# A change to a kernel

A Trainium2 kernel in raw Bass. Each change is traced through the code before it is run; then its result is given, and at the end why.

## The kernel

This version passes the check below. Parts that the changes do not touch are left out, as marked.

~~~python
import concourse.bass as bass
from concourse import mybir
from contextlib import ExitStack
F32 = mybir.dt.float32
F32R = mybir.dt.float32r
BF16 = mybir.dt.bfloat16
I32 = mybir.dt.int32
U32 = mybir.dt.uint32
ALU = mybir.AluOpType
ACT = mybir.ActivationFunctionType
AX = mybir.AxisListType
P = 128
# ... lines 13 to 19 left out
class Signal:
    def __init__(self, sem, steps=1, credit=0):
        self.sem, self.steps, self.credit = sem, steps, credit
# ... lines 23 to 30 left out
class DmaSignal:
    def __init__(self, sems, per_turn, credit=0):
        self.sems, self.per_turn, self.credit = sems, per_turn, credit
# ... lines 34 to 40 left out
class Chain:
    def __init__(self, eng, sem, links, r=None, p=0, times=2):
        self.eng, self.sem, self.links, self.count = eng, sem, links, 0
        self.r, self.p, self.times = r, p, times
    def mark(self, ins):
        self.count += 1
        ins.then_inc(self.sem, 1)
        return self.count
    def wait(self, count=None):
        self.eng.wait_ge(self.sem, self.value(self.count if count is None else count))
# ... lines 51 to 56 left out
def hold(eng, sem, value):
    eng.wait_ge(sem, value)
    eng.sem_inc(hold.counts[eng.engine], 1)
# ... lines 60 to 67 left out
def lm_block(nc, tokens, emb, w_qT, w_kT, w_v, pos_encT, ln_w, ln_b, in_wT, conv_w, conv_b, dt_bias, A_log,
             D_skip, norm_w, out_wT, w_router, w1, w2, bias, out, slots_dram):
    N_TILES = tokens.shape[1]
    T = N_TILES * P
    VOCAB, DM = emb.shape
    KD = DM // P
    L = 2 * P
    NB = T // L
    PAIRS = NB // 2
    DI = out_wT.shape[0]
    NH = dt_bias.shape[1]
    HD = DI // NH
    KI = DI // P
    NS = P
    CC = DI + 2 * NS
    MC = CC // P
    TAPS = conv_w.shape[2]
    NE = w_router.shape[2]
    FF = w1.shape[1]
    KF = FF // P
    CAP = 2 * T // NE
    NSLOT = NE * CAP
    JS = CAP // P
    GW = 4 * P
    NG = CAP // GW
# ... lines 93 to 99 stand in the diff
        def sem(name):
            return ctx.enter_context(nc.semaphore(name))
        def signal(name, steps=1, credit=0):
            return Signal(sem(name), steps, credit)
        def dma_signal(name, per_turn, credit=0):
            return DmaSignal([sem(f"{name}{p}") for p in range(2)], per_turn, credit)
# ... lines 106 to 110 left out
        W_IN = KD * in_wT.shape[1]
        staged = w_raw[:, :, :].rearrange("p w n -> p (w n)")
        w_in = staged[:, 0:W_IN].rearrange("p (k n) -> p k n", k=KD)
        wqk_in = staged[:, W_IN:W_IN + 2 * KD * DM].rearrange("p (s k n) -> p s k n", s=2, k=KD)
# ... lines 115 to 117 left out
        below = fb("below", [P, P])
# ... lines 119 to 121 left out
        e_iota = fb("e_iota", [P, NE])
        tok_all = fb("tok_all", [P, N_TILES + 4], I32)
        tok_neg = fb("tok_neg", [P, N_TILES], I32)
        below_r = fb("below_r", [P, P], F32R)
        wqk = fb("wqk", [P, KD, DM])
        wv = fb("wv", [P, KD, DM])
        w_in_hi = fb("w_in_hi", [P, KD, in_wT.shape[1]], F32R)
        w_in_lo = fb("w_in_lo", [P, KD, in_wT.shape[1]], F32R)
        w_dt = fb("w_dt", [P, KD, NH])
        w_out = fb("w_out", [P, KI, DM])
        posT = fb("posT", [P, KD, L])
        lnw = fb("lnw", [P, KD])
        lnb = fb("lnb", [P, KD])
        cw = fb("cw", [P, MC, TAPS])
        cb = fb("cb", [P, MC])
        nw = fb("nw", [P, KI])
        dtb = fb("dtb", [P, NH])
        alog = fb("alog", [P, NH])
        neg_a = fb("neg_a", [P, NH])
        dskip = fb("dskip", [P, NH])
        wr = fb("wr", [P, KD, NE])
        bias_b = fb("bias_b", [P, DM])
# ... lines 144 to 180 left out
        dty = pair("dty", [P, KD, NH]); dtn = pair("dtn", [P, KD, NH]); dtw = pair("dtw", [P, KD, NH])
        dts = pair("dts", [P, KD, NH]); dtq = pair("dtq", [P, KD, NH]); dtp = pair("dtp", [P, KD, NH])
        dt_ = pair("dt_", [P, KD, NH]); a_ = pair("a_", [P, KD, NH])
        a_hi = pair("a_hi", [P, KD, NH], F32R); a_lo = pair("a_lo", [P, KD, NH], F32R)
        ea = pair("ea", [P, NH]); edec = pair("edec", [P, NH])
# ... lines 186 to 188 left out
        lmax = pair("lmax", [P, KD]); lg = pair("lg", [P, KD, NE]); le = pair("le", [P, KD, NE])
        lsum = pair("lsum", [P, KD]); linv = pair("linv", [P, KD])
        top = pair("top", [P, KD, 8]); topi = pair("topi", [P, KD, 8], U32); topf = pair("topf", [P, KD, 2])
        oh = pair("oh", [P, KD, 2, NE]); ohs = pair("ohs", [P, KD, NE], BF16); ohp = pair("ohp", [P, KD, 2, NE])
# ... lines 193 to 196 left out
        eb = lambda name, shape, dt=F32: sb(name, shape, dt, second)
        w_hi = [eb(f"w_hi{q}", [P, 2, KD * FF], F32R) for q in range(2)]
        w_lo = [eb(f"w_lo{q}", [P, 2, KD * FF], F32R) for q in range(2)]
        xe = [eb(f"xe{q}", [P, JS, ROW]) for q in range(2)]
        xe_hi = [eb(f"xe_hi{g}", [P, KD, GW], F32R) for g in range(2)]
        xe_lo = [eb(f"xe_lo{g}", [P, KD, GW], F32R) for g in range(2)]
        hf = [eb(f"hf{g}", [P, GW]) for g in range(2)]
# ... lines 204 to 209 stand in the diff
        w_slot = [eb(f"w_slot{q}", [P, JS]) for q in range(2)]
        tok_slot = [eb(f"tok_slot{q}", [P, JS], I32) for q in range(2)]
# ... lines 212 to 223 stand in the diff
        s_nega = sem("s_nega")
        s_wqk = sem("s_wqk")
        s_template = sem("s_template")
        s_fill = sem("s_fill")
        s_dump = sem("s_dump")
# ... lines 229 to 254 left out
        nm2_ready = signal("nm2_ready"); v2_ready = signal("v2_ready"); hb_ready = signal("hb_ready")
        hb_stored = dma_signal("hb_stored", 16, 16)
# ... lines 257 to 269 left out
        xe_loaded = [dma_signal(f"xe{half_}_loaded", 16) for half_ in range(NG)]
        slot_info = sem("slot_info")
        xeT_psum = sem("xeT_psum")
        x_half = sem("x_half")
        xe_split = sem("xe_split")
        h_psum = sem("h_psum")
        hf_ready = sem("hf_ready")
        hhi_ready = sem("hhi_ready")
        hlo_ready = sem("hlo_ready")
# ... lines 279 to 284 stand in the diff
        def run_experts(loop, turn):
            with loop(1, NE // 2) as r:
                turn(r, False)
            turn(NE // 2, True)
        def bc(ap, shape):
            return ap.to_broadcast(shape)
        GROUPS = (2, 0, 1)
        XBC_BANK, Z_BANK, SEG_BANK = (2, 0, 3), (2, 0), (1, 3, 0, 2)
        CHOICES = KD * NE
        XS_BANK, YD_BANK, YT_BANK = (2, 1), (1, 0), (3, 1)
        PER_TURN = 2 * NG * KF
# ... lines 296 to 326 stand in the diff
            sp.wait_ge(w_in_split, 2)
            sp.wait_ge(s_wqk, 1)
            sp.dma_start(w_raw[:, 0, :].rearrange("p (k f) -> p k f", k=KD),
                         w1[0:DM, :].rearrange("(k p) f -> p k f", p=P)).then_inc(w_loaded, 16)
            sp.dma_start(w_raw[:, 1, :].rearrange("p (k f) -> p k f", k=KF),
                         w2[0:FF, :].rearrange("(k p) f -> p k f", p=P)).then_inc(w_loaded, 16)
            with sp.Fori(1, PAIRS + 1) as reg:
                r = Turn(reg)
                for p in range(2):
                    sp.wait_ge(hb_ready[p], hb_ready.now(r, p))
                    sp.dma_start(out[bass.ds(r.value(2 * L, p * L - 2 * L), L), :]
                                 .rearrange("(k p) n -> p k n", p=P), hb[p][:, :, :]).then_inc(hb_stored[p], 16)
            for p in range(2):
                sp.wait_ge(scattered[p], 64 * PAIRS)
                sp.wait_ge(hb_stored[p], 16 * (PAIRS + 1))
            sp.wait_ge(s_dump, 16)
            sp.wait_ge(part_done, 1)
            def load_weights(e):
                sp.wait_ge(w1_split, e)
                sp.wait_ge(w2_split, e)
                sp.dma_start(w_raw[:, 0, :].rearrange("p (k f) -> p k f", k=KD),
                             w1[bass.ds(e * DM, DM), :].rearrange("(k p) f -> p k f", p=P)).then_inc(w_loaded, 16)
                sp.dma_start(w_raw[:, 1, :].rearrange("p (k f) -> p k f", k=KF),
                             w2[bass.ds(e * FF, FF), :].rearrange("(k p) f -> p k f", p=P)).then_inc(w_loaded, 16)
# ... lines 351 to 357 left out
            with sp.Fori(1, NE // 2) as r:
                for q in range(2):
                    e = r * 2 + (q - 1)
                    load_weights(e)
                    sp.wait_ge(xeT_psum, e * NG)
                    sp.wait_ge(slot_info, e)
                    load_slots(e + 1, q)
            load_weights(NE - 1)
            sp.wait_ge(added, 16 * NE * JS)
            sp.wait_ge(expert_added, 2 + NE)
        @block.gpsimd
        def _(pool):
# ... lines 370 to 382 left out
            g.affine_select(out=below[:, :], in_=below[:, :], compare_op=ALU.is_gt, fill=0.0, base=0,
                            pattern=[[-1, P]], channel_multiplier=1)
            g.affine_select(out=before_b[:, :], in_=before_b[:, :], compare_op=ALU.is_gt, fill=0.0, base=0,
                            pattern=[[1, P]], channel_multiplier=-1)
            g.iota(e_iota[:, :], pattern=[[1, NE]], base=0, channel_multiplier=0,
                   allow_small_or_imprecise_dtypes=True)
            g.iota(tok_iota[:, :], pattern=[[P, KD]], base=0, channel_multiplier=1).then_inc(s_masks, 1)
            g.iota(zero_row[:, C_TOK:C_TOK + 1].bitcast(I32), pattern=[[0, 1]], base=T,
                   channel_multiplier=1).then_inc(s_template, 1)
            def take_tokens(p, col):
                g.tensor_copy(idx[p][:, :], tok_all[:, bass.ds(col, KD)]).then_inc(idx_ready[p], 1)
            def gather(p):
                for c in range(KD):
                    g.indirect_dma_start(xg[p][:, c, :], None, emb,
                                         bass.IndirectOffsetOnAxis(ap=idx[p][:, c:c + 1], axis=0))\
# ... lines 398 to 401 left out
            for p in range(2):
                pool.wait_ge(idx_ready[p], p + 1)
                gather(p)
            for p in range(2):
                pool.sem_inc(hb_stored[p], hb_stored.credit)
# ... lines 407 to 413 stand in the diff
                take_tokens(p, r.value(2 * KD, KD * p))
                hold(pool, idx_ready[p], idx_ready.now(r, p))
                gather(p)
            def norm_roots(r, p):
# ... lines 418 to 421 left out
                hold(pool, lnr_ready[p], lnr_ready.now(r, p))
                g.tensor_tensor(shift[p][:, :, :], lnr[p][:, :, :], bc(lnm[p][:, :].unsqueeze(1), [P, 2, KD]), ALU.mult)
                g.tensor_scalar(hu_s[p][:, :], lnr[p][:, 0, :], 1.0, 1.0, ALU.mult, ALU.add).then_inc(hu_coef[p], 1)
            def segment_inputs(r, p, c):
                pool.wait_ge(a_ready[p], a_ready.now(r, p))
                for part, a_part in ((seg_hi, a_hi), (seg_lo, a_lo)):
                    ins = g.tensor_tensor(part[p][:, c, :, :], bc(tri[:, :].unsqueeze(1), [P, NH, P]),
                                          bc(a_part[p][:, c, :].unsqueeze(2).bitcast(F32), [P, NH, P]), ALU.mult)
                ins.then_inc(seg_in[p], 1)
            def decayed_x(r, p):
                pool.wait_ge(edec_ready[p], edec_ready.now(r, p))
                pool.wait_ge(xdt_ready[p], xdt_ready.now(r, p, 1))
                g.tensor_tensor(xdec[p][:, :].rearrange("p (h d) -> p h d", h=NH),
                                xdt[p][:, 0, :].rearrange("p (h d) -> p h d", h=NH),
                                bc(edec[p][:, :].unsqueeze(2), [P, NH, HD]), ALU.mult).then_inc(xdec_ready[p], 1)
            def skip_x(r, p, c):
                pool.wait_ge(xs_ready[p], xs_ready.now(r, p, c + 1))
                g.tensor_tensor(xs[p][:, c, :].rearrange("p (h d) -> p h d", h=NH),
                                xs[p][:, c, :].rearrange("p (h d) -> p h d", h=NH),
                                bc(dskip[:, :].unsqueeze(2), [P, NH, HD]), ALU.mult).then_inc(skip_ready[p], 1)
# ... lines 442 to 444 left out
            def second_root(r, p):
# ... lines 446 to 448 left out
                g.tensor_tensor(nm2[p][:, :], lm2[p][:, :], lr2[p][:, :], ALU.mult).then_inc(nm2_ready[p], 1)
            def with_bias(r, p):
                pool.wait_ge(hb_stored[p], hb_stored.before(r, p))
                pool.wait_ge(h2_ready[p], h2_ready.now(r, p))
                g.tensor_tensor(hb[p][:, :, :], h2[p][:, :, :], bc(bias_b[:, :].unsqueeze(1), [P, KD, DM]),
                                ALU.add).then_inc(hb_ready[p], 1)
            def describe_rows(t, p):
                hold(pool, tok_next[p], tok_next.now(t, p, 0))
                hold(pool, ohs_ready[p], ohs_ready.now(t, p))
                g.tensor_copy(rows[p][:, :, C_TOK].bitcast(I32), tok_iota[:, :])
                g.tensor_copy(rows[p][:, :, C_E0], topf[p][:, :, 0])
                g.tensor_tensor(rows[p][:, :, C_W0:C_W0 + 2], top[p][:, :, 0:2],
                                bc(linv[p][:, :].unsqueeze(2), [P, KD, 2]), ALU.mult).then_inc(row_info[p], 1)
                g.tensor_tensor(tok_iota[:, :], tok_iota[:, :], tok_step[:, :], ALU.add).then_inc(tok_next[p], 1)
            def scatter_rows(t, p):
                pool.wait_ge(s_fill, 16)
                hold(pool, row_info[p], row_info.now(t, p))
                hold(pool, slot_ready[p], slot_ready.now(t, p))
                for c in range(KD):
                    for k in range(2):
                        g.indirect_dma_start(
                            slots_dram, bass.IndirectOffsetOnAxis(ap=slot[p][:, 2 * c + k:2 * c + k + 1], axis=0),
                            rows[p][:, c, :], None, bounds_check=NSLOT - 1, oob_is_err=False)\
                            .then_inc(scattered[p], 16)
            def free_rows(t, p):
                pool.wait_ge(scattered[p], scattered.now(t, p))
# ... lines 475 to 480 stand in the diff
                    norm_roots(f, p)
                if b:
                    skip_x(b, q, 0)
                    skip_x(b, q, 1)
# ... lines 485 to 488 left out
                    scatter_rows(t, p)
                if b:
                    gated_root(b, q)
                if f:
# ... lines 493 to 498 stand in the diff
                if f:
                    segment_inputs(f, p, 1)
            run_batches(g.Fori, half, PAIRS)
# ... lines 502 to 508 stand in the diff
                for j in range(JS):
                    if j % 2 == 0:
                        hold(pool, ye_ready, n * (JS // 2) + (2 + j // 2 + 1 - JS // 2))
                    g.indirect_dma_start(out, bass.IndirectOffsetOnAxis(ap=tok_slot[q][:, j:j + 1], axis=0),
# ... lines 513 to 529 stand in the diff
            def flat(t):
                return t.rearrange("p a b -> p (a b)")
            def query_side(r, p):
                act.wait_ge(tT_psum[p], tT_psum.now(r, p))
                copy(flat(tT[p][:, :, :]), bank[p][1][:, :], tT_ready[p])
            def score_exps(r, p):
                act.wait_ge(nmax_ready[p], nmax_ready.now(r, p))
                for c in range(KD):
                    ins = sc.activation(probs[p][:, c, :], bank[p][3][:, c * L:(c + 1) * L], ACT.Exp,
                                        bias=nmax[p][:, c:c + 1], accum_out=rsum[p][:, c:c + 1])
                ins.then_inc(probs_ready[p], 1)
            def normed(r, p):
                act.wait_ge(hu_coef[p], hu_coef.now(r, p))
                for c in range(KD):
                    ins = sc.activation(hn[p][:, c, :], bank[p][0][:, c * DM:(c + 1) * DM], ACT.Identity,
                                        scale=lnr[p][:, 1, c:c + 1], bias=shift[p][:, 1, c:c + 1])
                ins.then_inc(hn_ready[p], 1)
            def norm_2(t, p):
                act.wait_ge(nm2_ready[p], nm2_ready.now(t, p))
                act.wait_ge(rows_free[p], rows_free.before(t, p))
                for c in range(KD):
                    ins = sc.activation(rows[p][:, c, 0:DM], h2[p][:, c, :], ACT.Identity,
                                        scale=lr2[p][:, c:c + 1], bias=nm2[p][:, c:c + 1])
# ... lines 553 to 618 left out
            def half(p, f, b, t, nf):
# ... lines 620 to 670 left out
            act.sem_inc(hhi_ready, H_BANKS)
            def high_weights(n, q, m):
                if m == 0:
                    act.wait_ge(w_loaded, n * 32)
                    act.wait_ge(y_psum, n * (2 * NG))
# ... lines 676 to 678 left out
            def experts(r, last):
                for g in range(2 * NG):
                    for m in range(KF):
                        i = KF * g + m
                        act.wait_ge(h_psum, r * PER_TURN + (i + 1 - PER_TURN))
                        act.wait_ge(hlo_ready, r * PER_TURN + (i + 1 - PER_TURN))
                        sc.activation(hf[m % 2][:, :], h_bank[i % H_BANKS][:, :], ACT.Gelu_apprx_tanh)\
                            .then_inc(hf_ready, 1)
                        sc.activation(h_hi[:, m, :], h_bank[i % H_BANKS][:, :], ACT.Gelu_apprx_tanh)\
                            .then_inc(hhi_ready, 1)
                        if g % NG == NG - 1 and not (last and g // NG):
                            high_weights(r * 2 + g // NG, 1 - g // NG, m)
# ... lines 691 to 694 left out
        def _(dve):
# ... lines 696 to 698 left out
            def heads(t):
                return t.rearrange("p (h d) -> p h d", h=NH)
            prep = Chain(dve, s_prep, 0)
            dve.wait_ge(s_tok, 16)
            prep.mark(vc.tensor_scalar(tok_neg[:, :], tok_all[:, 0:N_TILES], 0.0, float(VOCAB), ALU.is_lt, ALU.mult))
            prep.wait()
            prep.mark(vc.tensor_tensor(tok_neg[:, :], tok_neg[:, :], tok_all[:, 0:N_TILES], ALU.add))
            prep.wait()
            vc.tensor_scalar(tok_all[:, 0:N_TILES], tok_neg[:, :], 0.0, float(VOCAB - 1), ALU.max, ALU.min)\
# ... lines 708 to 730 stand in the diff
            def half(p, f, b, t, nf):
                front = Chain(dve, front_chain, FRONT_LINKS, f, p)
                back = Chain(dve, back_chain, BACK_LINKS, b, 1 - p)
                routing = Chain(dve, routing_chain, ROUTING_LINKS, t, p)
                def norm_stats(ch, p, src, st6, mean_var):
                    for c in range(KD):
                        last = ch.mark(vc.bn_stats(st6[:, c, :], src[:, c, :]))
                    hold(dve, ch.sem, ch.value(last))
                    for c in range(KD):
                        last = ch.mark(vc.bn_aggr(mean_var[:, c, :], st6[:, c, :]))
                    ch.wait()
# ... lines 742 to 745 left out
                def scale_v(r, p):
                    dve.wait_ge(probs_ready[p], probs_ready.now(r, p))
                    front.mark(vc.reciprocal(rinv[p][:, :], rsum[p][:, :]))
                    front.wait()
                    dve.wait_ge(v_psum[p], v_psum.now(r, p))
                    vc.tensor_tensor(v[p][:, :, :], bank[p][2][:, :].rearrange("p (c d) -> p c d", c=KD),
                                     bc(rinv[p][:, :].unsqueeze(2), [P, KD, DM]), ALU.mult).then_inc(v_ready[p], 1)
# ... lines 753 to 763 left out
                def dt_in(r, p):
                    dve.wait_ge(dt_psum[p], dt_psum.now(r, p))
                    vc.tensor_tensor(dty[p][:, :, :], bank[p][1][:, 0:KD * NH].rearrange("p (c h) -> p c h", c=KD),
                                     bc(dtb[:, :].unsqueeze(1), [P, KD, NH]), ALU.add).then_inc(dty_ready[p], 1)
                def softplus(r, p, n):
# ... lines 769 to 773 left out
                    elif n <= terms + 8:
                        front.wait(softplus.last)
# ... lines 776 to 802 left out
                def conv(r, p, i):
# ... lines 804 to 806 left out
                    for back in range(1, TAPS):
                        for h in range(2):
                            m = 2 * j + h
                            if done[h]:
                                front.wait(done[h])
# ... lines 812 to 823 left out
                def mask_scores(r, p):
                    dve.wait_ge(bs_ready[p], bs_ready.now(r, p))
                    vc.tensor_tensor(gm[p][:, :, :], bank[p][3][:, P:3 * P].rearrange("p (c l) -> p c l", c=KD),
                                     bc(tri[:, :].unsqueeze(1), [P, KD, P]), ALU.mult).then_inc(gm_ready[p], 1)
                def times_dt(r, p, c):
                    dve.wait_ge(xs_ready[p], xs_ready.now(r, p, c + 1))
                    vc.tensor_tensor(heads(xdt[p][:, c, :]), heads(bank[p][XS_BANK[c]][:, :]),
                                     bc(dt_[p][:, c, :].unsqueeze(2), [P, NH, HD]), ALU.mult).then_inc(xdt_ready[p], 1)
                def decay_scores(r, p, c):
# ... lines 833 to 835 left out
                    vc.tensor_tensor(seg[p][:, c, :, :], seg[p][:, c, :, :], bc(gm[p][:, c, :].unsqueeze(1), [P, NH, P]),
                                     ALU.mult).then_inc(m_ready[c][p], 1)
                def gated(r, p, c, last):
                    dve.wait_ge(sz_ready[p], sz_ready.now(r, p, c + 1))
                    back.wait(last)
                    vc.tensor_tensor(y[p][:, c, :], y[p][:, c, :], sz[p][:, c, :], ALU.mult).then_inc(y_ready[p], 1)
# ... lines 842 to 850 left out
                def second_y(r, p):
                    back.wait(carried_y.last)
                    dve.wait_ge(skip_ready[p], skip_ready.now(r, p, 2))
                    back.mark(vc.tensor_tensor(y[p][:, 1, :], y[p][:, 1, :], xs[p][:, 1, :], ALU.add))
                    back.wait()
# ... lines 856 to 862 left out
                def residual(r, p):
# ... lines 864 to 875 left out
                    vc.tensor_scalar(lv2[p][:, :], mv2[p][:, :, 1], EPS, None, ALU.add).then_inc(lv2_ready[p], 1)
                    own.close()
                def router_in(t, p):
# ... lines 879 to 881 left out
                    routing.wait()
                    vc.tensor_tensor(lg[p][:, :, :], logits, bc(lmax[p][:, :].unsqueeze(2), [P, KD, NE]), ALU.add)\
                        .then_inc(lg_ready[p], 1)
                def router_top(t, p):
                    dve.wait_ge(le_ready[p], le_ready.now(t, p))
                    summed = routing.mark(vc.tensor_reduce(lsum[p][:, :], le[p][:, :, :], AX.X, ALU.add))
                    for c in range(KD):
                        last = routing.mark(vc.max(top[p][:, c, :], le[p][:, c, :]))
                    routing.wait(summed)
                    routing.mark(vc.reciprocal(linv[p][:, :], lsum[p][:, :]))
                    hold(dve, routing.sem, routing.value(last))
                    for c in range(KD):
                        routing.mark(vc.max_index(topi[p][:, c, :], top[p][:, c, :], le[p][:, c, :]))
                    routing.wait()
                    routing.mark(vc.tensor_copy(topf[p][:, :, :], topi[p][:, :, 0:2]))
                    routing.wait()
# ... lines 898 to 900 left out
                    routing.wait()
                    vc.tensor_tensor(ohs[p][:, :, :], oh[p][:, :, 0, :], oh[p][:, :, 1, :], ALU.add)\
                        .then_inc(ohs_ready[p], 1)
                def slots_of(t, p):
                    dve.wait_ge(pos_psum[p], pos_psum.now(t, p))
                    dve.wait_ge(slot_ready[p], slot_ready.before(t, p))
                    vc.tensor_tensor(ohp[p][:, :, :, :], oh[p][:, :, :, :],
                                     bc(bank[p][3][:, CHOICES:CHOICES + KD * NE].rearrange("p (c e) -> p c e", c=KD)
                                        .unsqueeze(2), [P, KD, 2, NE]), ALU.mult).then_inc(pos_taken[p], 1)
# ... lines 910 to 912 left out
                    routing.wait(summed)
# ... lines 914 to 916 left out
                    routing.wait(kept)
# ... lines 918 to 920 left out
                    routing.wait(placed)
                    vc.tensor_scalar(slot[p][:, :], sl[p][:, :], float(NSLOT), None, ALU.add).then_inc(slot_ready[p], 1)
                def count_choices(p):
                    for c in range(KD):
                        routing.mark(vc.tensor_tensor(oh_sum[:, :], oh_sum[:, :], ohs[p][:, c, :], ALU.add))
                        routing.wait()
# ... lines 927 to 978 left out
            dve.sem_inc(xe_split, 1)
            dve.sem_inc(hlo_ready, 2)
            dve.sem_inc(ye_ready, 2)
            prep.mark(vc.memset(e_now[:, :], 0.0))
            prep.wait()
            for m in range(CHUNKS // 2):
                dve.wait_ge(w_high, m + 1)
                at = slice(m * CHUNK, (m + 1) * CHUNK)
# ... lines 987 to 992 left out
            def experts(r, last):
                def slot_infos(e, q):
                    ch = Chain(dve, moe_chain_sem, MOE_LINKS, e, q)
                    for loaded in xe_loaded:
                        dve.wait_ge(loaded[q], loaded.now(e, q))
                    dve.wait_ge(expert_added, e.value(2, q - 1))
                    vc.tensor_tensor(wd[q][:, :], xe[q][:, :, C_W0], xe[q][:, :, C_W0 + 1], ALU.subtract)
                    ch.mark(vc.tensor_scalar(is_first[q][:, :], xe[q][:, :, C_E0], e_now[:, :], None, ALU.is_equal))
                    ch.wait()
                    ch.mark(vc.tensor_tensor(wd[q][:, :], wd[q][:, :], is_first[q][:, :], ALU.mult))
                    ch.wait()
                    vc.tensor_tensor(w_slot[q][:, :], wd[q][:, :], xe[q][:, :, C_W0 + 1], ALU.add)
                    vc.tensor_scalar(e_now[:, :], e_now[:, :], 1.0, None, ALU.add)
                    ch.mark(vc.tensor_copy(tok_slot[q][:, :], xe[q][:, :, C_TOK].bitcast(I32)))
                    hold(dve, ch.sem, ch.value(ch.count))
                    dve.sem_inc(slot_info, 1)
                    ch.close()
                def split_x(g):
                    dve.wait_ge(xeT_psum, r * (2 * NG) + (g + 1 - 2 * NG))
                    for k in range(KD):
                        vc.tensor_copy(xe_hi[g % 2][:, k, :], x_bank[k][:, :]).then_inc(x_half, 1)
                    for k in range(KD):
                        dve.wait_ge(x_half, r * (2 * NG * KD) + (g * KD + k + 1 - 2 * NG * KD))
                        ins = vc.tensor_tensor(xe_lo[g % 2][:, k, :], x_bank[k][:, :], xe_hi[g % 2][:, k, :].bitcast(F32),
                                               ALU.subtract)
                    ins.then_inc(xe_split, 1)
                def split_h(g):
                    for m in range(KF):
                        i = KF * g + m
# ... lines 1022 to 1027 stand in the diff
                        if half == NG - 1 and not (last and q):
                            low_weights(r * 2 + q, 1 - q, b, (w1_split, w2_split)[b])
                        j = 4 * half + 2 * b
                        dve.wait_ge(y_psum, r * (4 * NG) + (Y0 + 2 * g + b + 1 - 4 * NG))
                        vc.tensor_tensor(ye[q][:, j:j + 2, :], y_bank[b][:, :].rearrange("p (j d) -> p j d", j=2),
                                         bc(w_slot[q][:, j:j + 2].unsqueeze(2), [P, 2, DM]), ALU.mult)\
                            .then_inc(ye_ready, 1)
                if last is None:
                    split_x(0)
                    slot_infos(Turn(1), 0)
                    low_weights(1, 0, 1, w2_split)
                    return
                for g in range(2 * NG):
# ... lines 1041 to 1047 stand in the diff
                        slot_infos(Turn(r, 1), 0)
            experts(1, None)
            run_experts(vc.Fori, experts)
# ... lines 1051 to 1057 stand in the diff
                    ins = te.matmul(bank[0][0][:, m * DM:(m + 1) * DM], wqk_in[:, 0, k, m * P:(m + 1) * P],
                                    wqk_in[:, 1, k, :], start=(k == 0), stop=(k == KD - 1))
            ins.then_inc(s_wqk, 1)
            def transposes(p, b, srcs):
                for n, src in enumerate(srcs):
                    ins = te.transpose(bank[p][b][:, n * P:(n + 1) * P], src, ident[:, :])
# ... lines 1064 to 1068 left out
            def half(p, f, b, t, nf):
# ... lines 1070 to 1076 left out
                def values(r, p):
                    for c in range(KD):
                        for k in range(KD):
                            ins = te.matmul(bank[p][2][:, c * DM:(c + 1) * DM], xT[p][:, k, c * P:(c + 1) * P],
                                            wv[:, k, :], start=(k == 0), stop=(k == KD - 1))
# ... lines 1082 to 1109 left out
                def project_dt(r, p):
                    pe.wait_ge(w_in_split, 2)
# ... lines 1112 to 1148 left out
                def segment_sums(r, p, i):
                    c, half = i // 2, i % 2
# ... lines 1151 to 1178 left out
                def own_chunk(r, p, c):
# ... lines 1180 to 1183 left out
                    for h in range(NH):
# ... lines 1185 to 1187 left out
                def from_state(r, p):
                    pe.wait_ge(st_ready[p], st_ready.now(r, p))
                    pe.wait_ge(decay_ready[p], decay_ready.now(r, p))
                    te.matmul(bank[p][2][:, :], xc[p][:, KI + 1, P:2 * P], st[p][:, :], start=True, stop=True)\
                        .then_inc(yo_psum[p], 1)
                def to_yT(r, p, c):
                    pe.wait_ge(y_ready[p], y_ready.now(r, p, c + 1))
# ... lines 1195 to 1200 stand in the diff
                            ins = te.matmul(bank[p][0][:, c * DM:(c + 1) * DM], yT[p][:, c, k, :], w_out[:, k, :],
                                            start=(k == 0), stop=(k == KI - 1))
                    ins.then_inc(out_psum[p], 1)
                def to_v2T(t, p):
                    pe.wait_ge(v2_ready[p], v2_ready.now(t, p))
# ... lines 1206 to 1209 left out
                def route(t, p):
                    pe.wait_ge(v2T_ready[p], v2T_ready.now(t, p))
                    for c in range(KD):
                        for k in range(KD):
                            ins = te.matmul(bank[p][3][:, c * NE:(c + 1) * NE], v2T[p][:, k, c * P:(c + 1) * P],
                                            wr[:, k, :], start=(k == 0), stop=(k == KD - 1))
                    ins.then_inc(logit_psum[p], 1)
                def choices_before(t, p):
                    pe.wait_ge(ohs_ready[p], ohs_ready.now(t, p))
                    for c in range(KD):
                        dst = bank[p][3][:, CHOICES + c * NE:CHOICES + (c + 1) * NE]
                        te.matmul(dst, before_b[:, :], ohs[p][:, c, :], start=True, stop=False)
                        for cc in range(c):
                            te.matmul(dst, ones_b[:, :], ohs[p][:, cc, :], start=False, stop=False)
# ... lines 1224 to 1272 left out
                if b:
                    to_yT(b, q, 1)
                if f:
                    project_channels(f, p, 2)
                if b:
# ... lines 1278 to 1283 stand in the diff
            def three(out_, hi, lo, rhi, rlo, first_, last_):
                te.matmul(out_, hi, rhi, start=first_, stop=False)
                te.matmul(out_, hi, rlo, start=False, stop=False)
                return te.matmul(out_, lo, rhi, start=False, stop=last_)
            def experts(r, last):
                def turn_x(g):
                    q, half_ = g // NG % 2, g % NG
                    loaded = xe_loaded[half_]
                    pe.wait_ge(loaded[q], loaded.now(Turn(r, g // (2 * NG)), q))
                    pe.wait_ge(xe_split, r * (2 * NG) + (1 + g - 2 * NG))
                    for k in range(KD):
                        for j in range(4):
                            ins = te.transpose(x_bank[k][:, j * P:(j + 1) * P],
                                               xe[q][:, 4 * half_ + j, k * P:(k + 1) * P], ident[:, :])
                    ins.then_inc(xeT_psum, 1)
                def first_product(g):
                    q = g // NG
                    pe.wait_ge(w1_split, r * 2 + (q - 1))
                    pe.wait_ge(xe_split, r * (2 * NG) + (2 + g - 2 * NG))
                    for m in range(KF):
                        i = KF * g + m
                        pe.wait_ge(hhi_ready, r * PER_TURN + (i + 1 - PER_TURN))
                        for k in range(KD):
                            at = slice(k * FF + m * P, k * FF + (m + 1) * P)
# ... lines 1308 to 1313 stand in the diff
                    for b in range(2):
                        pe.wait_ge(ye_ready, r * (4 * NG) + (2 * g + b + 1 - 4 * NG))
                        for j in (2 * b, 2 * b + 1):
                            dst = y_bank[b][:, (j % 2) * DM:(j % 2 + 1) * DM]
                            for m in range(KF):
                                if j == 0:
                                    pe.wait_ge(hlo_ready, r * PER_TURN + (2 + KF * g + m + 1 - PER_TURN))
                                at = slice(m * DM, (m + 1) * DM)
                                ins = three(dst, h_hi[:, m, j * P:(j + 1) * P], h_lo[:, m, j * P:(j + 1) * P],
                                            w_hi[q][:, 1, at], w_lo[q][:, 1, at], m == 0, m == KF - 1)
                        ins.then_inc(y_psum, 1)
                if last is None:
                    turn_x(0)
                    return
                for g in range(2 * NG):
# ... lines 1329 to 1335 stand in the diff
           L0_attn_in_proj_w, L0_attn_conv_w, L0_attn_conv_b, L0_attn_dt_bias, L0_attn_A_log, L0_attn_D,
           L0_attn_norm_w, L0_attn_out_proj_w, L0_ffn_w_router, L0_ffn_w1, L0_ffn_w2, L0_ffn_bias):
    import numpy as np
    import concourse.bacc as bacc
    from concourse.bass_utils import run_bass_kernel_spmd
# ... lines 1341 to 1349 left out
    laid_out = {
        "tokens": by_lane(x.reshape(-1)),
        "emb": A(L0_tok_emb),
        "w_qT": A(L0_tok_w_q).T, "w_kT": A(L0_tok_w_k).T, "w_v": A(L0_tok_w_v),
        "pos_encT": by_lane(A(L0_tok_pos_enc)[:length].T),
        "ln_w": by_lane(L0_attn_ln_w), "ln_b": by_lane(L0_attn_ln_b),
        "in_wT": A(L0_attn_in_proj_w).T,
        "conv_w": by_lane(L0_attn_conv_w), "conv_b": by_lane(L0_attn_conv_b),
        "dt_bias": A(L0_attn_dt_bias)[None], "A_log": A(L0_attn_A_log)[None], "D_skip": A(L0_attn_D)[None],
# ... lines 1359 to 1374 left out
~~~

## The check

Each version is built for the chip and then run in the instruction-level simulator with its race detector on. The run must end, and the outputs must be finite and agree with the reference within bounds. A version can fail by a data race, a semaphore race, a deadlock, NaN or inf, wrong values, a read of memory that it has not written, or a refusal by the build. The simulator fills memory that was never written with NaN and refuses most reads of bytes that still belong to an earlier tile.

## Change 1, to the kernel above

~~~diff
--- before.py
+++ after.py
@@ -93,7 +93,7 @@
     ROW = slots_dram.shape[1]
     C_W0, C_E0, C_TOK = DM, DM + 2, DM + 3
     assert (L, KD, MC, NS, TAPS) == (256, 2, 6, 128, 4) and NH * P == 1024 and NE == 8 and HD * NH == 4 * P
-    FRONT_LINKS, BACK_LINKS, RESIDUAL_LINKS, ROUTING_LINKS, MOE_LINKS, N_EARLY, N_LOADS = 29, 4, 4, 14, 3, 4, 12
+    FRONT_LINKS, BACK_LINKS, RESIDUAL_LINKS, ROUTING_LINKS, MOE_LINKS, N_EARLY, N_SMALL = 29, 4, 4, 14, 3, 2, 10
     with ExitStack() as ctx:
         def sb(name, shape, dt=F32, c=ctx):
             return c.enter_context(nc.sbuf_tensor(name, shape, dt))
@@ -204,6 +204,7 @@
         h_hi = eb("h_hi", [P, KF, GW], F32R)
         h_lo = eb("h_lo", [P, KF, GW], F32R)
         ye = [eb(f"ye{q}", [P, JS, DM]) for q in range(2)]
+        base = eb("base", [P, JS, DM])
         e_now = eb("e_now", [P, 1])
         is_first = [eb(f"is_first{q}", [P, JS]) for q in range(2)]
         wd = [eb(f"wd{q}", [P, JS]) for q in range(2)]
@@ -212,12 +213,17 @@
         second.close()
         bank = [[ctx.enter_context(nc.psum_tensor(f"bank{p}{i}", [P, 512], F32)) for i in range(4)]
                 for p in range(2)]
+        s_qk = sem("s_qk")
         s_early = sem("s_early")
-        s_consts = sem("s_consts")
+        s_small = sem("s_small")
+        s_win = sem("s_win")
+        s_wout = sem("s_wout")
+        w_out_ready = sem("w_out_ready")
         w_in_split = sem("w_in_split")
         s_tok = sem("s_tok")
         hold.counts = {nc.vector.engine: sem("dve_held"), nc.gpsimd.engine: sem("pool_held")}
         s_clamped = sem("s_clamped")
+        s_below = sem("s_below")
         s_masks = sem("s_masks")
         s_mask0 = sem("s_mask0")
         s_prep = sem("s_prep")
@@ -279,6 +285,7 @@
         y_psum = sem("y_psum")
         ye_ready = sem("ye_ready")
         added = sem("added")
+        fetched = sem("fetched")
         expert_added = sem("expert_added")
         H_BANKS, Y0, CHUNKS = 4, 4 * NG, KF
         CHUNK = 2 * KD * FF // CHUNKS
@@ -296,31 +303,20 @@
         h_bank = bank[0]
         x_bank = bank[1][0:2]
         y_bank = bank[1][2:4]
+        LAST_BANKS = (y_bank[0], y_bank[1], x_bank[0], x_bank[1])
         block = ctx.enter_context(nc.Block())
         @block.sync
         def _(sp):
             sp.dma_start(tok_all[:, 0:N_TILES], tokens).then_inc(s_tok, 16)
-            early = [
-                (wqk_in[:, 0, :, :], w_qT.rearrange("(k p) n -> p k n", p=P)),
-                (wqk_in[:, 1, :, :], w_kT.rearrange("(k p) n -> p k n", p=P)),
-                (posT[:, :, :], pos_encT),
-                (wv[:, :, :], w_v.rearrange("(k p) n -> p k n", p=P)),
-            ]
-            loads = [
-                (w_in[:, :, :], in_wT.rearrange("(k p) n -> p k n", p=P)),
-                (w_out[:, :, :], out_wT.rearrange("(k p) n -> p k n", p=P)),
-                (lnw[:, :], ln_w), (lnb[:, :], ln_b), (cw[:, :, :], conv_w), (cb[:, :], conv_b),
-                (nw[:, :], norm_w), (wr[:, :, :], w_router),
-                (dtb[:, :], bc(dt_bias, [P, NH])), (alog[:, :], bc(A_log, [P, NH])),
-                (dskip[:, :], bc(D_skip, [P, NH])), (bias_b[:, :], bc(bias, [P, DM])),
-            ]
-            assert (len(early), len(loads)) == (N_EARLY, N_LOADS)
-            for dst, src in early:
-                sp.dma_start(dst, src).then_inc(s_early, 16)
-            for dst, src in loads:
-                sp.dma_start(dst, src).then_inc(s_consts, 16)
+            sp.dma_start(wqk_in[:, 0, :, :], w_qT.rearrange("(k p) n -> p k n", p=P)).then_inc(s_qk, 16)
+            sp.dma_start(wqk_in[:, 1, :, :], w_kT.rearrange("(k p) n -> p k n", p=P)).then_inc(s_qk, 16)
+            sp.dma_start(posT[:, :, :], pos_encT).then_inc(s_early, 16)
+            sp.dma_start(wv[:, :, :], w_v.rearrange("(k p) n -> p k n", p=P)).then_inc(s_early, 16)
+            sp.dma_start(w_in[:, :, :], in_wT.rearrange("(k p) n -> p k n", p=P)).then_inc(s_win, 16)
+            sp.dma_start(w_out[:, :, :], out_wT.rearrange("(k p) n -> p k n", p=P)).then_inc(s_wout, 16)
             sp.wait_ge(s_template, 1)
-            sp.wait_ge(s_consts, 16 * N_LOADS)
+            sp.wait_ge(s_win, 16)
+            sp.wait_ge(s_wout, 16)
             sp.dma_start(slots_dram.rearrange("(n p) c -> p n c", p=P),
                          zero_row[:, :].unsqueeze(1).to_broadcast([P, NSLOT // P, ROW])).then_inc(s_fill, 16)
             sp.dma_start(out[T:T + P, :], zero_row[:, 0:DM]).then_inc(s_dump, 16)
@@ -407,7 +403,16 @@
             pool.sem_inc(rows_free.sem, rows_free.credit)
             pool.sem_inc(tok_next.sem, tok_next.credit)
             pool.wait_ge(s_masks, 1)
-            pool.wait_ge(s_consts, 16 * N_LOADS)
+            pool.wait_ge(s_small, 16 * N_SMALL)
+            pool.wait_ge(s_win, 16)
+            g.tensor_copy(w_dt[:, :, :], w_in[:, :, DI + CC:])
+            g.tensor_copy(w_in_hi[:, :, :], w_in).then_inc(w_in_split, 1)
+            pool.wait_ge(w_in_split, 1)
+            g.tensor_tensor(w_in_lo[:, :, :], w_in, w_in_hi[:, :, :].bitcast(F32), ALU.subtract)\
+                .then_inc(w_in_split, 1)
+            pool.wait_ge(s_wout, 16)
+            g.tensor_tensor(w_out[:, :, :], w_out[:, :, :], bc(nw[:, :].unsqueeze(2), [P, KI, DM]), ALU.mult)\
+                .then_inc(w_out_ready, 1)
             def gather_next(r, p):
                 hold(pool, xT_psum[p], xT_psum.now(r, p))
                 hold(pool, gathered[p], gathered.before(r, p))
@@ -475,6 +480,8 @@
                 pool.sem_inc(rows_free[p], 1)
             def half(p, f, b, t, nf):
                 q = 1 - p
+                if t and not f:
+                    with_bias(t, p)
                 if b:
                     decayed_x(b, q)
                 if f:
@@ -493,6 +500,7 @@
                     segment_inputs(f, p, 0)
                 if t:
                     free_rows(t, p)
+                if t and f:
                     with_bias(t, p)
                 if b:
                     second_root(b, q)
@@ -502,7 +510,7 @@
             for p in range(2):
                 pool.wait_ge(gathered[p], gathered.credit * (PAIRS + 1))
                 pool.wait_ge(scattered[p], 64 * PAIRS)
-            pool.wait_ge(hb_ready.sem, 2 * PAIRS)
+                pool.wait_ge(hb_stored[p], hb_stored.credit * (PAIRS + 1))
             pool.sem_inc(part_done, 1)
             pool.sem_inc(expert_added, 2)
             def add_results(n, q):
@@ -513,17 +521,43 @@
                                          ye[q][:, j, :], None, compute_op=ALU.add).then_inc(added, 16)
                     hold(pool, added, n * (16 * JS) + (16 * j + 16 - 16 * JS))
                 pool.sem_inc(expert_added, 1)
+            def fetch_sums():
+                for j in range(JS):
+                    g.indirect_dma_start(base[:, j, :], None, out,
+                                         bass.IndirectOffsetOnAxis(ap=tok_slot[1][:, j:j + 1], axis=0))\
+                        .then_inc(fetched, 16)
+            def write_sums():
+                for j in range(JS):
+                    hold(pool, ye_ready, 2 + (NE - 1) * (JS // 2) + (j // 2 + 1 if j < JS // 2 else j + 1 - JS // 4))
+                    g.indirect_dma_start(out, bass.IndirectOffsetOnAxis(ap=tok_slot[1][:, j:j + 1], axis=0),
+                                         ye[1][:, j, :], None).then_inc(added, 16)
+                    pool.wait_ge(added, 16 * (JS * (NE - 1) + j + 1))
+                pool.sem_inc(expert_added, 1)
             def experts(r, last):
-                for q in range(2):
-                    add_results(r * 2 + (q - 1), q)
+                add_results(r * 2 - 1, 0)
+                if last:
+                    pool.wait_ge(slot_info, NE)
+                    fetch_sums()
+                    write_sums()
+                else:
+                    add_results(r * 2, 1)
             run_experts(g.Fori, experts)
         @block.scalar
         def _(act):
             sc = nc.scalar
+            small = [
+                (lnw[:, :], ln_w), (lnb[:, :], ln_b), (cw[:, :, :], conv_w), (cb[:, :], conv_b),
+                (nw[:, :], norm_w), (wr[:, :, :], w_router),
+                (dtb[:, :], bc(dt_bias, [P, NH])), (alog[:, :], bc(A_log, [P, NH])),
+                (dskip[:, :], bc(D_skip, [P, NH])), (bias_b[:, :], bc(bias, [P, DM])),
+            ]
+            assert len(small) == N_SMALL
+            for dst, src in small:
+                act.dma_start(dst, src).then_inc(s_small, 16)
             act.wait_ge(s_wqk, 1)
             sc.activation(wqk[:, :, :].rearrange("p k n -> p (k n)"), bank[0][0][:, :], ACT.Copy,
                           scale=float(DM) ** -0.5).then_inc(s_wqk, 1)
-            act.wait_ge(s_consts, 16 * N_LOADS)
+            act.wait_ge(s_small, 16 * N_SMALL)
             sc.activation(neg_a[:, :], alog[:, :], ACT.Exp).then_inc(s_nega, 1)
             def copy(dst, src, signal_, func=ACT.Copy, **kw):
                 sc.activation(dst, src, func, **kw).then_inc(signal_, 1)
@@ -708,23 +742,15 @@
                 .then_inc(s_clamped, 1)
             for sig in (h2_ready, slot_ready):
                 dve.sem_inc(sig.sem, sig.credit)
+            dve.wait_ge(s_masks, 1)
+            vc.tensor_copy(below_r[:, :], below[:, :]).then_inc(s_below, 1)
             def embedded(r, p):
                 dve.wait_ge(xT_psum[p], xT_psum.now(r, p))
                 vc.scalar_tensor_tensor(out=flat(xT[p][:, :, :]), in0=bank[p][3][:, :], scalar=float(DM) ** 0.5,
                                         in1=flat(posT[:, :, :]), op0=ALU.mult, op1=ALU.add).then_inc(xT_ready[p], 1)
             dve.wait_ge(s_early, 16 * N_EARLY)
             embedded(Turn(1), 0)
-            dve.wait_ge(s_consts, 16 * N_LOADS)
-            dve.wait_ge(s_masks, 1)
-            prep.mark(vc.tensor_copy(below_r[:, :], below[:, :]))
-            prep.wait()
-            vc.tensor_copy(w_dt[:, :, :], w_in[:, :, DI + CC:])
-            vc.tensor_copy(w_in_hi[:, :, :], w_in).then_inc(w_in_split, 1)
-            dve.wait_ge(w_in_split, 1)
-            for k in range(KI):
-                vc.tensor_scalar(w_out[:, k, :], w_out[:, k, :], nw[:, k:k + 1], None, ALU.mult)
-            vc.tensor_tensor(w_in_lo[:, :, :], w_in, w_in_hi[:, :, :].bitcast(F32), ALU.subtract)\
-                .then_inc(w_in_split, 1)
+            dve.wait_ge(s_small, 16 * N_SMALL)
             dve.wait_ge(s_nega, 1)
             prep.mark(vc.tensor_scalar(neg_a[:, :], neg_a[:, :], -1.0, None, ALU.mult))
             prep.wait()
@@ -1022,6 +1048,22 @@
                         dve.wait_ge(hhi_ready, r * PER_TURN + (H_BANKS + i + 1 - PER_TURN))
                         vc.tensor_tensor(h_lo[:, m, :], hf[m % 2][:, :], h_hi[:, m, :].bitcast(F32), ALU.subtract)\
                             .then_inc(hlo_ready, 1)
+                def weigh_onto(g):
+                    half = g % NG
+                    if half == 0:
+                        dve.wait_ge(fetched, 16 * JS)
+                    for j in range(4 * half, 4 * half + 4):
+                        if half == 0:
+                            row, at = y_bank[j // 2], (j % 2) * DM
+                            dve.wait_ge(y_psum, Y0 + 4 * NG * (NE // 2 - 1) + 2 * g + j // 2 + 1)
+                        else:
+                            row, at = LAST_BANKS[j - 4], 0
+                            dve.wait_ge(y_psum, Y0 + 4 * NG * (NE // 2 - 1) + 2 * g + j - 4 + 1)
+                        ins = vc.scalar_tensor_tensor(out=ye[1][:, j, :], in0=row[:, at:at + DM],
+                                                      scalar=w_slot[1][:, j:j + 1], in1=base[:, j, :],
+                                                      op0=ALU.mult, op1=ALU.add)
+                        if half or j % 2:
+                            ins.then_inc(ye_ready, 1)
                 def weigh(g):
                     q, half = g // NG, g % NG
                     for b in range(2):
@@ -1041,7 +1083,10 @@
                     split_h(g)
                     if not (last and g + 1 == 2 * NG):
                         split_x(g + 1)
-                    weigh(g)
+                    if last and g >= NG:
+                        weigh_onto(g)
+                    else:
+                        weigh(g)
                     if g + 1 == NG:
                         slot_infos(Turn(r), 1)
                     if g + 1 == 2 * NG and not last:
@@ -1051,7 +1096,7 @@
         @block.tensor
         def _(pe):
             te = nc.tensor
-            pe.wait_ge(s_early, 16 * N_EARLY)
+            pe.wait_ge(s_qk, 32)
             pe.wait_ge(s_masks, 1)
             for m in range(KD):
                 for k in range(KD):
@@ -1195,6 +1240,7 @@
                     transposes(p, YT_BANK[c], [y[p][:, c, k * P:(k + 1) * P] for k in range(KI)])\
                         .then_inc(yT_psum[p], 1)
                 def project_out(r, p):
+                    pe.wait_ge(w_out_ready, 1)
                     pe.wait_ge(yT_ready[p], yT_ready.now(r, p))
                     for c in range(KD):
                         for k in range(KI):
@@ -1278,6 +1324,8 @@
                     project_out(b, q)
             to_xT(Turn(1), 0)
             pe.wait_ge(s_wqk, 2)
+            pe.wait_ge(s_early, 16 * N_EARLY)
+            pe.wait_ge(s_below, 1)
             run_batches(te.Fori, half, PAIRS)
             pe.wait_ge(part_done, 1)
             pe.sem_inc(y_psum, Y0)
@@ -1308,6 +1356,18 @@
                             ins = three(h_bank[i % H_BANKS][:, :], w_hi[q][:, 0, at], w_lo[q][:, 0, at],
                                         xe_hi[g % 2][:, k, :], xe_lo[g % 2][:, k, :], k == 0, k == KD - 1)
                         ins.then_inc(h_psum, 1)
+                def last_product(g):
+                    for j in range(4):
+                        if j < 2:
+                            pe.wait_ge(ye_ready, r * (4 * NG) + (2 * g + j + 1 - 4 * NG))
+                        for m in range(KF):
+                            if j == 0:
+                                pe.wait_ge(hlo_ready, r * PER_TURN + (2 + KF * g + m + 1 - PER_TURN))
+                            at = slice(m * DM, (m + 1) * DM)
+                            ins = three(LAST_BANKS[j][:, 0:DM], h_hi[:, m, j * P:(j + 1) * P],
+                                        h_lo[:, m, j * P:(j + 1) * P], w_hi[1][:, 1, at], w_lo[1][:, 1, at],
+                                        m == 0, m == KF - 1)
+                        ins.then_inc(y_psum, 1)
                 def second_product(g):
                     q = g // NG
                     pe.wait_ge(w2_split, r * 2 + (q - 1))
@@ -1329,7 +1389,10 @@
                     first_product(g)
                     if not (last and g + 1 == 2 * NG):
                         turn_x(g + 1)
-                    second_product(g)
+                    if last and g + 1 == 2 * NG:
+                        last_product(g)
+                    else:
+                        second_product(g)
             experts(1, None)
             run_experts(te.Fori, experts)
 def kernel(x, L0_tok_emb, L0_tok_w_q, L0_tok_w_k, L0_tok_w_v, L0_tok_pos_enc, L0_attn_ln_w, L0_attn_ln_b,
~~~

### Trace

1. Hunks in order.
- Constants: `N_SMALL` is 10 and `N_EARLY` is 2.
- New `base` [P, JS, DM] in the second stack.
- New semaphores `s_qk`, `s_small`, `s_win`, `s_wout`, `w_out_ready`, `s_below`, `fetched`; `s_consts` goes.
- `LAST_BANKS` names four banks of `bank[1]`.
- sync: the start loads are split over semaphores.
- gpsimd: takes over `w_dt`, `w_in_hi`, `w_in_lo`, `w_out`; moves `with_bias` when `t and not f`; waits `hb_stored`; gains `fetch_sums` and `write_sums`.
- scalar: issues ten small loads.
- vector: loses the weight preparation, gains `s_below` and `weigh_onto`.
- tensor: new waits, and `last_product`.

2. Start loads. `s_qk` gets 2 × 16 and tensor waits 32, the full total. `s_early` gets 32 from `posT` and `wv`. Vector waits it before `embedded`, and tensor waits it before `run_batches`, where `values` reads `wv`. `s_small` gets 160, waited in full by scalar, vector and gpsimd. Every wait is for a whole total, so the warning that an intermediate DMA count proves nothing does not bite.

3. Who covers `wr` on tensor, which does not wait `s_small`? `project_dt` has `pe.wait_ge(w_in_split, 2)`, and gpsimd makes those increments after `pool.wait_ge(s_small, 16 * N_SMALL)`. `route` belongs to a later stage than `project_dt`. The order is transitive. `bias_b` and `dskip` are read by gpsimd after its own wait; `dtb` is read by vector after its own.

4. Weight split on gpsimd. `w_in_hi` is written with an increment to 1, and `pool.wait_ge(w_in_split, 1)` stands before the subtract reads it. The Trainium skill warns that consecutive Pool instructions do not order the eight cores; here there is a semaphore, and each core works on its own partitions anyway. The `w_dt` copy has no increment, but each core finishes it before its share of the subtract, so count 2 covers it. Operands are all SBUF, legal for GpSimd. `sp.wait_ge(w_in_split, 2)` and `sp.wait_ge(s_wqk, 1)` still guard the overwrite of `w_raw`.

5. `w_out` is multiplied in place after `s_wout` 16, with `nw` covered by `s_small`. `pe.wait_ge(w_out_ready, 1)` stands first in `project_out`. `below_r` is written after `s_masks`, and tensor waits `s_below` before the batches. The removed `prep.mark` shortens the chain by one, but `wait` takes `self.count`, so the visible waits follow. Any wait on `s_prep` in lines left out cannot be seen.

6. Could the start form a cycle? Vector clamps the tokens and increments `s_clamped` before waiting `s_masks`. gpsimd issues both gathers before waiting on the loads. Tensor needs `s_qk`, `s_masks` and gathers for `to_xT`; nothing there needs `w_in_split`. Scalar issues its loads before any wait. No cycle.

7. Moved `with_bias`. In halves without `f` it goes before `decayed_x`. It needs `h2_ready.now(t, p)`; the residual of that batch was the `b` stage of the preceding half, so no work later in this gpsimd half feeds it. There is still one call per half, in the same order, so `hb_ready` counts keep their meaning.

8. Sizes for the tail: two halves of four columns give NG = 2 and JS = 8. NE = 8 and DM = 256, so `base` adds 8 KiB. KF is not printed, but W_IN + 2·KD·DM = 3600 must fit in `w_raw`, so FF is about 1024. The printed expert buffers then come to about 156 KiB plus 16 KiB for `w_raw`. The complete total cannot be formed, but nothing printed nears 208 KiB.

9. Fetch order. At r = 4, `add_results(7, 0)` ends with `added` held at 7·128 + 128 − 128 = 896 = 16·56, so every earlier add has landed. The plain stores of `out` are covered by the new wait on `hb_stored[p]` of 16·(PAIRS + 1), which counts the 16 of credit. `s_dump` is waited by sync before the expert slot loads; `xe_loaded`, `slot_infos` and `slot_info` carry that order to gpsimd. `tok_slot[1]` for expert 8 is ready at `slot_info` 8: one early call, four with q = 1, three with q = 0.

10. Can vector's wait on `fetched` hang? `slot_infos(Turn(4), 1)` runs at the end of g = 1 and needs `expert_added` 8, that is 2 + 6 experts. gpsimd then needs `ye_ready` for expert 7, which `weigh(0)` and `weigh(1)` have already given. The fetch yields 8·16 = 128, the value waited at g = 2. No cycle.

11. `ye_ready` values. Before g = 2 it is 2 + 28 = 30. `weigh_onto(2)` increments after j = 1 and j = 3: 31, 32. `weigh_onto(3)` increments at each j: 33 to 36. `write_sums` holds 31, 31, 32, 32, then 30 + (j − 1): 33, 34, 35, 36. They agree. `ye[1]` was last read by expert 6's adds, already closed by `expert_added` 8 on vector.

12. `y_psum` values. `weigh_onto` waits 8 + 24 + 2g + …: at g = 2 these are 37, 37, 38, 38, where `second_product(2)` increments twice from 36. At g = 3 they are 39, 40, 41, 42, matching the four increments of `last_product`.

13. PSUM banks. `last_product` waits `ye_ready` 32 + (6 + j + 1 − 8) = 31 and 32 before reusing `y_bank[0]` and `y_bank[1]`; those counts mean that the reads at g = 2 are complete. For j = 2, 3 there is no direct wait on the x banks. They were last read by `split_x(3)`, and `first_product(3)` waits `xe_split` 16 + 2 + 3 − 4 = 17, which is one credit plus all sixteen splits. That closes them; `turn_x` is skipped after g = 3. Each j has its own bank, so vector's reads do not meet tensor's writes. The missing `w2_split` wait is covered by `second_product(2)`, which waits 8 for the same expert.

14. New vector operands. `scalar_tensor_tensor` has one PSUM input, an SBUF tensor and a `[P, 1]` SBUF scalar, all starting at partition 0. `w_slot[1]` is behind the hold in `slot_infos`. This is legal.

15. Is a plain write of base + w·y right where rows repeat? Real tokens choose two distinct experts, so each occurs once in expert 8. Empty slots carry T + p, unique in one DMA; repeats over j touch only the dump rows, and each write waits `added` in full before the next. Reads of `out` precede all writes, through `fetched` 128 and then `ye_ready`. The final `added` is 16·64 and `expert_added` is 10, as sync expects.

16. No fault was found. The riskiest access is `last_product` into the x banks; `pe.wait_ge(xe_split, ...)` in `first_product` at 17 closes it. Next is the gather from `out`, closed by the hold on `added` at 896 and the `hb_stored` wait. What is left is unseen lines and the space total. The forecast is a pass.

Verdict before the run: it passes the check (chance of passing: 88 in 100).

### Result

The version passed the check. It also gave the right result on a Trainium2 chip.

## Why change 1 passed

A near version failed with a data race:

~~~text
RaceCondition: Single-core race (core 0)
WRITE(out) without proper synchronization with prior op WRITE(out) that updates added to 992, but this WRITE only waited on added >= 896. Both are SDMA packets (numbered per (queue, engine) ring, over the whole run, in the order their producers registered them): prior is packet #169 on SWDGE queue 0 (qPoolDynamic) engine 0; current is packet #170 on SWDGE queue 0 (qPoolDynamic) engine 0: same ring (engine 0), but no packet from #169 up to (not including) #170 carries DMB or WB, and a bit on the later packet itself orders nothing before it. Remedy: DMB or WB on the earlier packet (or one betwee [cut]
[cut]
~~~

From that version to this one:

~~~diff
--- before.py
+++ after.py
@@ -532,4 +532,5 @@
                     g.indirect_dma_start(out, bass.IndirectOffsetOnAxis(ap=tok_slot[1][:, j:j + 1], axis=0),
                                          ye[1][:, j, :], None).then_inc(added, 16)
+                    pool.wait_ge(added, 16 * (JS * (NE - 1) + j + 1))
                 pool.sem_inc(expert_added, 1)
             def experts(r, last):
~~~

The place most easily broken is `write_sums`: eight scatters into `out` with plain writes. Every unused slot carries a dump row, from `zero_row`'s iota with `base=T`, so different j can name the same dump rows.

`pool.wait_ge(added, 16 * (JS * (NE - 1) + j + 1))` keeps it right. With JS = 8 and NE = 8 it is 896 + 16·(j + 1), so each scatter has fully landed before the next is issued.

The near version lacks only that line. Its message names a WRITE(out) that updates `added` to 992, and a later WRITE(out) that had waited only for 896. 992 is 896 + 16·6, so the earlier write is j = 5; the later is likely j = 6, meeting on dump rows. 896 is the last hold in `add_results(7, 0)`. The `ye_ready` holds order each source tile, not the writes.

The rule is in the Trainium skill's DMA page: two DMAs are not ordered even on one engine and queue; a wait on the first one's completion semaphore orders them. The message agrees: same ring, no ordering bit.

`add_results` already holds `added` after each scatter. Whether the near version harms a chip is not run.

The trace in hindsight. The forecast was right. Step 15 decided it: repeats over j touch only dump rows, and "each write waits `added` in full before the next". That is the line the near version lacked.

The counts recompute: 896, `ye_ready` 31 to 36, `y_psum` 37 to 42, `xe_split` 17, final `added` 1024.

Step 16 ranked the x banks and the gather as riskiest, while the near run failed at the scatters.

Step 7 leaned on `run_batches` and the start of `residual`, step 15 on the slot load's layout, and step 8 on an incomplete space total, all left out. The pass settles these for the simulator, and the chip run gave the right result.

To carry over. When accumulating scatters are replaced by plain indirect writes that may share rows, such as a dump row for unused slots, check that each write waits for the previous one's full completion count; the same queue does not order them.
